# A change to a kernel

A Trainium2 kernel in raw Bass. Each change is traced through the code before it is run; then its result is given, and at the end why.

## The kernel

This version passes the check below. Parts that the changes do not touch are left out, as marked.

~~~python
import concourse.bass as bass
from concourse import mybir
from contextlib import ExitStack
import numpy as np
FP32 = mybir.dt.float32
BF16 = mybir.dt.bfloat16
U32 = mybir.dt.uint32
ALU = mybir.AluOpType
ACT = mybir.ActivationFunctionType
AX = mybir.AxisListType.X
P = 128
B, S, D, DP1 = 8, 512, 256, 4
KD = D // P
NH, HD = 16, 16
# ... lines 15 to 19 left out
TB = S // P
# ... lines 21 to 47 left out
    def __init__(self, eng, sem, base=0):
        self.eng, self.sem, self.base, self.n = eng, sem, base, 0
# ... lines 50 to 63 left out
    def sem(self, name):
        self.used.append(self.nc.alloc_semaphore(f"{self.name}_{name}"))
        return self.used[-1]
# ... lines 67 to 74 left out
def col(env, name, k=0):
    a, n = COLS[name]
    return env.cols[:, a + k:a + k + 1]
class Ahead:
    def __init__(self, region, sem):
        self.region, self.sem, self.at, self.loads = region, sem, 0, []
# ... lines 81 to 94 left out
    def row(self, src):
# ... lines 96 to 110 left out
def pass_constants(nc, env, io):
    a = Area(nc, "const")
    with a.ctx:
# ... lines 114 to 117 left out
        def _(sp):
# ... lines 119 to 123 left out
            blank = env.o[:, 0:2, :].rearrange("p a d -> p (a d)")
            flat = io["diag_parts"].rearrange("c b a x -> (c b a x)").rearrange("(p x) -> p x", p=P)
            sp.dma_start(flat, blank.bitcast(BF16)[:, 0:flat.shape[1]]).then_inc(env.s_blank, 16)
            flat = io["diag"].rearrange("b a x -> (b a x)").rearrange("(p x) -> p x", p=P)
            sp.dma_start(flat, blank[:, 0:flat.shape[1]]).then_inc(env.s_blank, 16)
# ... lines 129 to 292 left out
        self.nc, self.env = nc, env
# ... lines 294 to 301 left out
        nc, env = self.nc, self.env
# ... lines 303 to 309 left out
        nc, env = self.nc, self.env
# ... lines 311 to 325 left out
HALF = NH // 2
# ... lines 327 to 330 left out
def load_stacks(sp, io, m, b, qs, ks, sem, runs=RUNS):
    for at, n in runs:
        rows = slice(0, 2 * HD * n, 2) if at == 0 else slice(2 * HD * (at - 3) + 1, 2 * HD * (at - 3 + n), 2)
        for dst, slot in ((qs, 0), (ks, SLOTS - n)):
            src = io["qk_parts"][m, slot:slot + n, :, bass.ds(1 + TB * b, TB), :].rearrange("c (d h) n t -> (c d) h (n t)", d=HD)
            sp.dma_start(dst[rows, :, :], src).then_inc(sem, 16)
STACKS = 16 * 2 * len(RUNS)
def pass_qkv(nc, env, io):
    a = Area(nc, "qkv")
    ps = env.ps
    with a.ctx:
# ... lines 342 to 365 left out
        def _(sp):
# ... lines 367 to 388 left out
            def class_value_rows():
                sp.wait_ge(env.s_blank, 32)
# ... lines 391 to 513 left out
        def _(pool):
# ... lines 515 to 518 left out
            def class_value():
                ch = Chain(pool, c_v0)
                row = v[0:1, 0, :, :].rearrange("p h d -> p (h d)")
                pool.wait_ge(s_va, 1)
                pool.sem_inc(s_took, 1)
                ch.link(nc.gpsimd.tensor_copy(v0p[:, 0, :], row))
                pool.sem_inc(s_took, 1)
                ch.link(nc.gpsimd.tensor_tensor(v0r[:, :], row, v0p[:, 0, :], ALU.subtract))
# ... lines 527 to 611 left out
class Half:
# ... lines 613 to 616 left out
    def load_stacks(self, sp, io, b, runs=RUNS):
        load_stacks(sp, io, self.n, b, self.qs, self.ks, self.s_stacks, runs)
    def load_values(self, sp, io, b):
        at, f = self.n * HALF * (HD + 1), HALF * (HD + 1)
        sp.dma_start(self.v[:, :, :], io["v_all"][bass.ds(1 + TB * b, TB), :, at:at + f].rearrange("n p f -> p n f"))\
            .then_inc(self.s_values, 16)
class Causal:
# ... lines 624 to 634 left out
    def load_class_values(self, sp, io, runs):
        for at, n in runs:
            for c in range(n):
                for half in range(2):
                    row = NH * (at + c) + HALF * half
                    sp.dma_start(self.vb[row:row + HALF, half, :],
# ... lines 641 to 648 left out
def pass_causal(nc, env, io):
# ... lines 650 to 652 left out
    with a.ctx:
# ... lines 654 to 671 left out
        def weighed(j, kt):
            at = kt * S - kt * (kt - 1) // 2 * P
            return w[:, j, at:at + S - kt * P]
# ... lines 675 to 690 left out
        def _(pe):
# ... lines 692 to 697 left out
            def scores(b, g, kt):
                q = STEPS * b + TB * g + kt
                half, hh = g // 2, HG * (g % 2)
                if kt == 0 and g % 2 == 0:
                    pe.wait_ge(s_stacks[half], STACKS * (b + 1))
                for j in range(HG):
                    last_q, last_j = divmod(HG * q + j - len(BANKS), HG)
                    past(pe, s_p[last_j] if last_j % 2 else s_relu[last_j], last_q + 1)
                    nc.tensor.matmul(ps[:, bank_of(q, j), kt * P:S], halves[half].ks[:, hh + j, kt * P:(kt + 1) * P],
                                     halves[half].qs[:, hh + j, kt * P:S], start=True, stop=True).then_inc(s_sc[j], 1)
# ... lines 708 to 716 left out
            def values(b, g, kt):
                q = STEPS * b + TB * g + kt
                half, hh = g // 2, HG * (g % 2)
                bank = 4 + g % 2
                for j in range(HG):
                    pe.wait_ge(s_p[j], q + 1)
                    last = nc.tensor.matmul(ps[2 * HD * j:2 * HD * j + HD + 1, bank, kt * P:S],
                                            halves[half].v[:, kt, (hh + j) * (HD + 1):(hh + j + 1) * (HD + 1)],
                                            weighed(j, kt), start=False, stop=(kt == TB - 1),
# ... lines 726 to 753 left out
        def _(act):
            def weigh(b, g, kt):
                q = STEPS * b + TB * g + kt
                for j in (0, 2):
                    act.wait_ge(s_sc[j], q + 1)
                    past(act, s_pv, q - TB + 1)
                    nc.scalar.activation(weighed(j, kt), ps[:, bank_of(q, j), kt * P:S], ACT.Relu).then_inc(s_relu[j], 1)
# ... lines 761 to 774 left out
        def _(pool):
            pool.wait_ge(s_const, CONSTS)
            for b in range(0, B):
                for g in range(NG):
                    for kt in range(TB):
                        for j in (0, 2):
                            pool.wait_ge(s_relu[j], STEPS * b + TB * g + kt + 1)
                            nc.gpsimd.tensor_tensor(weighed(j, kt)[:, 0:P], weighed(j, kt)[:, 0:P], causal[:, 0:P],
                                                    ALU.mult).then_inc(s_p[j], 1)
        @block.vector
        def _(dve):
# ... lines 786 to 795 left out
            def weigh(b, g, kt):
                q = STEPS * b + TB * g + kt
                for j in (1, 3):
                    dve.wait_ge(s_sc[j], q + 1)
                    past(dve, s_pv, q - TB + 1)
                    nc.vector.scalar_tensor_tensor(weighed(j, kt), ps[:, bank_of(q, j), kt * P:S], 0.0,
                                                   causal[:, 0:S - kt * P], ALU.max, ALU.mult).then_inc(s_p[j], 1)
# ... lines 803 to 863 left out
    for q, sem in zip(rows, done):
# ... lines 865 to 889 left out
    for q, sem in zip(rows, masked):
# ... lines 891 to 893 left out
    for q, (sem, value) in zip(rows, gaps):
        dve.wait_ge(sem, value)
        q.ch.did(nc.vector.scalar_tensor_tensor(q.val, q.gap, MAGIC, q.val, ALU.add, ALU.add))
    for q, sem in zip(rows, done):
# ... lines 898 to 900 left out
def pass_mlp(nc, env, io):
# ... lines 902 to 905 left out
    with a.ctx:
# ... lines 907 to 1020 left out
        def _(dve):
# ... lines 1022 to 1039 left out
            def round_weights(n):
                if isinstance(n, int) and n == 0:
                    fp4.wait(dve)
                piece = fp4.region[:, bass.ds(PIECE * n, PIECE)]
# ... lines 1044 to 1063 left out
def pass_fp4(nc, env, io):
# ... lines 1065 to 1068 left out
    with a.ctx:
# ... lines 1070 to 1090 left out
        s_wT, s_wc, s_blank = (a.sem(n) for n in ("wT", "wc", "blank"))
# ... lines 1092 to 1098 left out
        def _(sp):
            env.ahead["ssm"].start(sp)
            env.ahead["scan"].start(sp)
            sp.wait_ge(s_blank, 1)
            runs = io["sorted"].rearrange("(p n c) d -> p n (c d)", p=P, c=BLANK)
            n = runs.shape[1] // 3
            zero = env.x[:, 0:BLANK, :].rearrange("p (a c) d -> p a (c d)", a=1)
            for i in range(3):
                sp.dma_start(runs[:, i * n:(i + 1) * n, :], zero.to_broadcast([P, n, BLANK * D])).then_inc(env.s_blank_z, 16)
# ... lines 1108 to 1246 left out
        def _(dve):
            nc.vector.memset(env.x[:, 0:BLANK, :], 0.0).then_inc(s_blank, 1)
# ... lines 1249 to 1284 left out
            for s in range(NT - 3, NT):
                row = (row_h(s, s % 2),)
                normalize_blocks(nc, row, (s_hm,))
                if s < NT - 1:
                    product(s + 1, (s + 1) % 2)
                snap_blocks(dve, nc, row, ((s_hg, s + 1),), (s_hr,))
# ... lines 1291 to 1293 left out
SEQ = 1 + S
# ... lines 1295 to 1474 left out
            def convolve(b):
                n = b + 1
                w = width(b)
                for m in range(MI):
                    ch = Chain(dve, c_dve, 4 + (DC - 1) * (MI * (n - 1) + m)) if w == S else None
                    dve.wait_ge(s_xb, MI * n + m + 1)
                    past(dve, s_xs, MI * (n - 1) + m + 1)
                    wc = [col(env, "w_conv", DC * m + j) for j in range(DC)]
                    if w == B:
                        nc.vector.tensor_scalar(cv[:, m, 0:w], xb[:, m, H:H + w], wc[DC - 1], None, ALU.mult).then_inc(s_cv, 1)
                        continue
                    ch.link(nc.vector.tensor_scalar(cv[:, m, :], xb[:, m, 0:S], wc[0], None, ALU.mult))
                    for j in range(1, DC):
                        ins = nc.vector.scalar_tensor_tensor(cv[:, m, :], xb[:, m, j:j + S], wc[j], cv[:, m, :],
                                                             ALU.mult, ALU.add)
                        if j < DC - 1:
                            ch.link(ins)
                        else:
                            ins.then_inc(s_cv, 1)
            nc.vector.memset(xb[:, :, 0:H - 1], 0.0)
            norm(-1)
            convolve(-1)
            ch = Chain(dve, c_dve)
            for m in range(MI):
                ch.did(nc.vector.tensor_copy(xb[:, m, H - 1:H], xb[:, m, H:H + 1]))
            ch.wait()
            dve.sem_inc(s_xb0, 1)
            norm(0)
            with dve.Fori(1, B) as b:
                norm(b)
                convolve(b - 1)
            convolve(B - 1)
CAP = (NT + 1) * P
NSLOT = 2 * NT + E - 1
ROWS = E * CAP + NSLOT * P
ROUTE = E + E + NT + E * E + NSLOT
GC = E + 2 * NH
BLANK = 5
# ... lines 1513 to 1518 stand in the diff
    T_Z, V, CN, GT = 0, 2, 3, 5
# ... lines 1520 to 1526 stand in the diff
        scan = env.ahead["scan"]
        b_dt, w_out, group = scan.b_dt, scan.w_out, scan.group
        pre = env.ahead["moe"]
        wqk, wv, wg, we, b_g, b_v, route = pre.wqk, pre.wv, pre.wg, pre.we, pre.b_g, pre.b_v, pre.route
        pos, gates = env.pos, env.gates
        base, iota, steps, upto, number = (route[:, i:i + n] for i, n in
                                           ((0, E), (E, E), (2 * E, NT), (2 * E + NT, E * E), (2 * E + NT + E * E, NSLOT)))
        flat_o, flat_x = (x.rearrange("p n d -> p (n d)") for x in (env.o[:, :, :], env.x[:, :, :]))
        t = flat_o[:, 0:8 * SEQ].rearrange("p (n t) -> p n t", n=8)
        ys = flat_o[:, 6 * S * 2:6 * S * 2 + SEQ]
        x = env.planes
        w_b = flat_x[:, 6 * S * 2:6 * S * 2 + B * D].rearrange("p (b d) -> p b d", b=B)
        y0 = a.sb("y0", [P, P])
        bias_q = a.sb("bias_q", [P, KD])
        kq = a.sb("kq", [P, KD, 2, B, NH])
        wgc = a.sb("wgc", [P, KD, B, GC])
        bias_c = a.sb("bias_c", [P, B, GC])
        z = a.sb("zn", [P, NZ, D])
        zT = a.sb("zT", [P, 4, D])
        rest = a.sb("rest", [P, 2, QK_W])
        parts = a.sb("parts", [P, NQ, 2, SLOTS, P], BF16)
        v = a.sb("v", [P, NV, NH, HD + 1])
        lg0 = a.sb("lg0", [P, E])
        top = a.sb("top", [P, NT, E])
        ex = a.sb("ex", [P, NT, E])
        total = a.sb("total", [P, NT])
        share = a.sb("share", [P, NT])
        which = a.sb("which", [P, E], U32)
        chosen = a.sb("chosen", [P, 3, 2, E], BF16)
        place = a.sb("place", [P, 2, E])
        place_f = a.sb("place_f", [P, 2])
        tri = a.sb("tri", [P, 2, P], BF16)
        start = a.sb("start", [1, 3, E], BF16)
        one = a.sb("one", [1, P], BF16)
        full = a.sb("full", [1, E, NT])
        blocks = a.sb("blocks", [1, 3, E])
        order = a.sb("order", [1, E, E])
        room = env.heads.room
        after = room.rearrange("p a t -> p (a t)")[0:1, 0:2 * NSLOT * E].rearrange("p (n j e) -> p n j e", n=2, e=E)
        slot_f = a.sb("slot_f", [1, 3, NSLOT])
        slot_row = a.sb("slot_row", [1, NSLOT], U32)
        slot_e = a.sb("slot_e", [1, NSLOT], U32)
        b_rep = a.sb("b_rep", [P, E, D])
        zs_6 = a.sb("zs", [P, NS, D])
        zs = [zs_6[:, i, :] for i in range(NS)] + [zT[:, i, :] for i in range(NY - NS)]
        y = [z[:, i, :] for i in range(NY)]
        staged = zs_6.rearrange("p n d -> p (n d)")
        wT = staged[:, 0:8 * P].rearrange("p (w k i) -> p w k i", w=2, k=KD)
        b_qk = staged[:, 8 * P:12 * P].rearrange("p (n q) -> p n q", n=4)
        zsT = room[:, 2, :].rearrange("p (n d) -> p n d", n=2)
        w_now = room[:, 0:2, :].rearrange("p n (k d) -> p n k d", k=KD)
        st = a.sb("st", [P, 2, 2, 6])
        mv = a.sb("mv", [P, 2, 2, 2])
        rs = a.sb("rs", [P, 2, 2])
        ve = a.sb("ve", [P, 2, 2])
        nm = a.sb("nm", [P, 2, 2])
        no = a.sb("no", [P, 1])
        warm = a.sb("warm", [P, 1])
        bias_4 = a.sb("bias_4", [P, 4])
        s_u, s_e, s_l, s_m, s_a, s_ys, s_y0, s_h0, s_mm, s_h, c_dve = (
            a.sem(n) for n in ("u", "e", "l", "m", "a", "ysc", "y0s", "h0", "mm", "h", "c_dve"))
        s_fold, s_kq, s_kq0, s_in, s_wT, s_wTs, s_M, s_wg, s_bc, s_q0 = (
            a.sem(n) for n in ("fold", "kqs", "kq0", "in", "wTp", "wTs", "M", "wgs", "bcs", "q0"))
        s_stat, s_rs, s_z, c_ln, c_rs = (a.sem(n) for n in ("stat", "rss", "zs_", "c_ln", "c_rs"))
        s_T, s_zT, s_g, s_mx, s_ex, s_qk, s_v, s_p0, s_rest, s_p1, s_p2, s_va = (
# ... lines 1592 to 1598 stand in the diff
        U, ABS, EX, LN1, DEL, M, AA, AABS = range(8)
        BX, HS = U, ABS
        def live(s):
            return 0 <= s < NT
        def members(p):
            return (0,) if p < 0 else (2 * p + 1, 2 * p + 2)
        def pair_of(s):
            return (s - 1) // 2
        def part_at(u, c, n):
            return parts[:, u, n % 2, c if n < 2 else SLOTS - 1 - c, :]
        def bias_of(n):
            return bias_q[:, n:n + 1] if n < 2 else col(env, "bk1", n - 2)
        @block.sync
        def _(sp):
            sp.dma_start(b_rep[:, :, :].rearrange("p e d -> p (e d)"),
                         io["b_experts"].rearrange("e d -> (e d)").rearrange("(a n) -> a n", a=1).to_broadcast([P, E * D]))\
                .then_inc(s_in, 16)
            def values_out(s):
                sp.wait_ge(s_va, s + 1)
                sp.dma_start(io["v_all"][s], v[:, s % NV, :, :].rearrange("p h d -> p (h d)")).then_inc(s_vout[s % NV], 16)
            def parts_out(s):
                u = (s - 1) % NQ
                sp.wait_ge(s_p2, s)
                sp.dma_start(io["qk_parts"][:, :, :, s, :].rearrange("m j p t -> p (m j) t"),
                             parts[:, u, :, :, :].rearrange("p m j t -> p (m j) t")).then_inc(s_out[u], 16)
            values_out(0)
            for s in range(1, NT - 2):
                values_out(s)
                parts_out(s)
                if s == 12:
                    sp.wait_ge(s_ys, 2)
                    for w in range(NQ):
                        sp.wait_ge(s_out[w], 16 * 2)
                    for w in range(NV):
                        sp.wait_ge(s_vout[w], 16 * 2)
                    env.heads.load_class(sp, io)
                if s >= 12 and s % 4 == 0 and s < 28:
                    env.heads.load_piece(sp, io, 0, 0, 0, (s - 12) // 4)
            sp.wait_ge(s_slots, 1)
            for i in range(NZ):
                sp.wait_ge(s_scat[i], 32 * ((NT - i + NZ - 1) // NZ))
            sp.wait_ge(s_wTs, 2)
            for j in range(NSLOT):
                if j == NS:
                    for s in (NT - 2, NT - 1):
                        values_out(s)
                        parts_out(s)
                    sp.wait_ge(s_qk, NT - 1)
                    sp.wait_ge(s_v, NT)
                row = sp.value_load(slot_row[0:1, j:j + 1], min_val=0, max_val=ROWS - P)
                past(sp, s_dT, j - NY + 1)
                sp.dma_start(zs[j % NY], io["sorted"][bass.ds(row, P), :]).then_inc(s_zs[j % NY], 16)
# ... lines 1651 to 1658 stand in the diff
                sp.wait_ge(s_vout[w], 16 * ((NT + NV - 1 - w) // NV))
        @block.tensor
        def _(pe):
            pe.wait_ge(s_fold, 1)
            nc.tensor.matmul(ps[:, CN, 0:E], one[:, :], start[:, 0, :], start=True, stop=False, skip_group_check=True)
            nc.tensor.matmul(ps[:, GT, 64:64 + 2 * E], one[:, :], start[:, 1:3, :].rearrange("p n e -> p (n e)"),
                             start=True, stop=True, skip_group_check=True)
            for w in range(2):
                for k in range(KD):
                    for i in range(KD):
                        last = nc.tensor.transpose(ps[:, (6, 7)[w], (KD * k + i) * P:(KD * k + i + 1) * P],
                                                   wqk[:, i, (2 * w + k) * P:(2 * w + k + 1) * P], env.ident[:, :])
                last.then_inc(s_wT, 1)
            def carry(p):
                if p == 1:
                    pe.wait_ge(s_wTs, 2)
                past(pe, s_h, p - 1)
                for i in range(2):
                    at = 1 + ((2 * p + i) % TB) * P
                    last = nc.tensor.matmul(ps[:, Y[p % 2], i * D:(i + 1) * D], ys[:, at:at + P], w_b[:, 2 * p // TB, :],
                                            start=True, stop=True)
                last.then_inc(s_mm, 1)
            def transposes(s):
                pe.wait_ge(s_z, s + 1)
                past(pe, s_zT, s)
                for k in range(KD):
                    last = nc.tensor.transpose(ps[:, T_Z, k * P:(k + 1) * P], z[:, s % NZ, k * P:(k + 1) * P], env.ident[:, :])
                last.then_inc(s_T, 1)
            def gate(s):
                pe.wait_ge(s_zT, s + 1)
                past(pe, s_chosen, s)
                past(pe, s_place, s - 1)
                if s == 1:
                    pe.wait_ge(s_wg, KD)
                    pe.wait_ge(s_bc, 1)
                b, width = (0, E) if s == 0 else ((s - 1) // TB, GC)
                for k in range(KD):
                    last = nc.tensor.matmul(ps[:, GT, 0:width], zT[:, s % 4, k * P:(k + 1) * P], wgc[:, k, b, 0:width],
# ... lines 1697 to 1785 left out
            def turn(j):
                pe.wait_ge(s_zs[j % NY], 16 * (j // NY + 1))
                past(pe, s_dz, j - 1)
                for k in range(KD):
                    last = nc.tensor.transpose(ps[:, D_T[j % 2], k * P:(k + 1) * P], zs[j % NY][:, k * P:(k + 1) * P],
                                               env.ident[:, :])
                last.then_inc(s_dT, 1)
            def expert(j):
                pe.wait_ge(s_dz, j + 1)
                pe.wait_ge(s_dW, j + 1)
                past(pe, s_y, j - 1)
# ... lines 1797 to 1799 left out
                last.then_inc(s_dM, 1)
# ... lines 1801 to 1806 left out
        def _(act):
# ... lines 1808 to 1863 left out
            act.wait_ge(s_slots, 1)
            for j in range(NSLOT):
                e = act.value_load(slot_e[0:1, j:j + 1], min_val=0, max_val=E - 1)
                past(act, s_dM, j - NW + 1)
                nc.scalar.copy(w_now[:, j % NW, :, :].rearrange("p k d -> p (k d)"),
                               we[:, bass.ds(e, 1), :].rearrange("p a f -> p (a f)")).then_inc(s_dW, 1)
        @block.gpsimd
        def _(pool):
# ... lines 1872 to 1886 left out
            def scatter(s):
                pool.wait_ge(s_place, s + 1)
                for j in range(2):
                    nc.gpsimd.indirect_dma_start(io["sorted"], bass.IndirectOffsetOnAxis(ap=pos[:, s, j:j + 1], axis=0),
# ... lines 1891 to 1893 left out
            pool.wait_ge(env.s_blank_z, 48)
# ... lines 1895 to 1903 left out
            pool.wait_ge(s_slots, 1)
            for j in range(NSLOT - LAST):
                row = pool.value_load(slot_row[0:1, j:j + 1], min_val=0, max_val=ROWS - P)
                pool.wait_ge(s_y, j + 1)
                nc.gpsimd.dma_start(io["sorted"][bass.ds(row, P), :], y[j % NY]).then_inc(s_yout[j % NY], 16)
            for i in range(NY):
                pool.wait_ge(s_yout[i], 16 * ((NSLOT - LAST - i + NY - 1) // NY))
        @block.vector
        def _(dve):
# ... lines 1913 to 1944 left out
            nc.vector.tensor_tensor(ys, t[:, HS, :], x[:, Z_IN, :], ALU.mult).then_inc(s_ys, 1)
            dve.wait_ge(s_ys, 1)
            nc.vector.tensor_scalar(y0[:, 0:B], group, ys[:, 0:1], None, ALU.mult).then_inc(s_ys, 1)
# ... lines 1948 to 2015 left out
            def slots():
# ... lines 2017 to 2038 left out
                nc.vector.tensor_scalar(slot_row[:, :], slot_f[:, 1, :], float(P), None, ALU.mult).then_inc(s_slots, 1)
                dve.wait_ge(s_slots, 1)
# ... lines 2041 to 2048 left out
            def turned(j):
                dve.wait_ge(s_dT, j + 1)
                past(dve, s_dM, j - 1)
                nc.vector.tensor_copy(zsT[:, j % 2, :], ps[:, D_T[j % 2], 0:D]).then_inc(s_dz, 1)
            def result(j):
# ... lines 2054 to 2056 left out
                dve.wait_ge(s_dM, j + 1)
                past(dve, s_yout[j % NY], 16 * (j // NY))
                nc.vector.tensor_tensor(y[j % NY], ps[:, D_Y[j % 2], 0:D],
                                        b_rep[:, bass.ds(e, 1), :].rearrange("p a d -> p (a d)"), ALU.add).then_inc(s_y, 1)
# ... lines 2061 to 2063 left out
            for i in range(NT + 4):
# ... lines 2065 to 2081 left out
                if i - 2 == NT - 1:
                    slots()
# ... lines 2084 to 2091 left out
VW = HALF * (HD + 1)
LOADED = STACKS + 16
class Heads:
    def __init__(self, env, keep):
# ... lines 2096 to 2107 left out
        self.s_load, self.s_w = keep.sems("load", 4), keep.sem("heads_w")
    def load(self, sp, io, b, half, buf):
        load_stacks(sp, io, half, b, self.qs[:, buf, :, :], self.ks[:, buf, :, :], self.s_load[buf])
        sp.dma_start(self.v[:, buf, :, :], io["v_all"][bass.ds(1 + TB * b, TB), :, half * VW:(half + 1) * VW]
# ... lines 2112 to 2138 left out
def slots():
    for s in range(UNITS + 2):
        yield Slot(s)
def pass_attend(nc, env, io):
# ... lines 2143 to 2149 left out
    SC, MX, CTX, MISC = 0, RING, 2 * RING, 2 * RING + 1
    with a.ctx:
# ... lines 2152 to 2185 left out
            a.sem(n) for n in ("msc", "mxs", "nm", "A", "AT", "np", "D1", "P", "pss", "B", "PT", "C", "t2", "D",
                               "ocs", "oo"))
        s_sc, s_p = (a.sems(n, HG) for n in ("sc", "p"))
        land = env.early[0][:, 0:8 * D].rearrange("p (n d) -> p n d", n=8)
        s_land, s_e, s_e1 = a.sems("land", 8), a.sem("e"), a.sem("e1")
        s_pv, s_ctxs, s_t, s_n, s_o, c_max, c_cls, c_div, s_cw, s_took, s_zero, s_cls, s_out, c_parts = (
            a.sem(n) for n in ("pv", "ctxs", "t", "n", "os", "c_max", "c_cls", "c_div", "cws", "took", "zero",
                               "cls", "out", "c_parts"))
        block = a.block()
        STEPS = 2 * TB
        def weighed(j, k):
            return (w_a, w_b)[k // 2 % 2][:, j, k % 2, :]
        @block.sync
        def _(sp):
            def store(b):
                sp.wait_ge(s_o, NG * b + NG)
                sp.sem_inc(s_took, 1)
                sp.dma_start(io["out"][bass.ds(b, 1), 1:S + 1, :].rearrange("a (t p) d -> p (a t) d", p=P),
                             env.h[:, bass.ds(1 + TB * b, TB), :]).then_inc(s_out, 16)
            def class_rows():
                sp.wait_ge(env.s_blank, 32)
                for half in range(2):
                    sp.dma_start(io["diag"][:, half, :].rearrange("b (h x) -> b h x", h=HALF)[:, :, 0:HD + 1],
                                 v0[:, half * VW:(half + 1) * VW].rearrange("b (h d) -> b h d", d=HD + 1)).then_inc(s_diag, 16)
                sp.wait_ge(s_v0p, 1)
                for c in range(3):
                    for half in range(2):
                        sp.dma_start(io["diag_parts"][c, :, half, :].rearrange("b (h x) -> b h x", h=HALF)[:, :, 0:HD + 1],
                                     v0p[:, c, half * VW:(half + 1) * VW].rearrange("b (h d) -> b h d", d=HD + 1))\
                            .then_inc(s_diag, 16)
                sp.wait_ge(s_diag, 128)
                sp.wait_ge(s_zero, 1)
                for at, n in GROUPS:
                    for c in range(n):
                        sp.dma_start(vb[at + HALF * c:at + HALF * (c + 1), :, :, :].rearrange("h b a x -> h (b a) x"),
                                     io["diag_parts"][c, :, :, 0:HALF * HALF * 2 * HD]
                                     .rearrange("b a (h x) -> h (b a) x", h=HALF)).then_inc(s_vb, 16)
                sp.dma_start(vbd[:, :, :, :, :].rearrange("h b a g d -> h (b a) (g d)"),
# ... lines 2224 to 2229 stand in the diff
            for x in slots():
                if x.has(1):
                    u = x.half(1)
                    sp.wait_ge(s_np, x.n(1) + 1)
                    past(sp, s_pv, STEPS * (x.n(1) - 1))
                    sp.sem_inc(s_took, 1)
                    for c in range(3):
                        sp.dma_start(qs[R + c:R + c + 1, x.buf(1), :, :], nparts[NR:NR + HALF, c, :]).then_inc(s_nmd[u], 16)
                if x.has(2) and (x.i is not None or x.s + 2 < UNITS):
                    sp.wait_ge(s_pv, STEPS * (x.n(2) + 1))
                    sp.sem_inc(s_took, 1)
                    heads.load(sp, io, x.b(-2), x.half(2), x.buf(2))
                if x.has(1):
                    sp.wait_ge(s_oc, x.n(1) + 1)
                    sp.sem_inc(s_took, 1)
                    sp.dma_start(io["o_cls"][bass.ds(x.b(1), 1), u * HALF * HD:(u + 1) * HALF * HD],
                                 oc[:, :, :].rearrange("p h d -> p (h d)")).then_inc(s_oo, 16)
                if x.follows() and x.half(3) == 1:
                    store(x.b(3))
            sp.wait_ge(s_oo, 16 * UNITS)
            sp.dma_start(cls[:, :], io["o_cls"]).then_inc(s_clsin, 16)
            store(B - 1)
            sp.wait_ge(s_cls, 1)
            sp.dma_start(io["out"][:, 0, :], env.h[0:B, 0, :]).then_inc(s_out, 16)
            sp.wait_ge(s_out, 16 * (B + 1))
        @block.tensor
        def _(pe):
            pe.wait_ge(s_prod, 1)
            for half in range(2):
                for m in range(KD):
                    last = nc.tensor.matmul(ps[0:HALF, MISC, half * B:(half + 1) * B],
                                            env.head_mask[:, m, half * HALF:(half + 1) * HALF], prod[:, m, :],
                                            start=(m == 0), stop=(m == KD - 1))
            last.then_inc(s_self, 1)
            def max_scores(x, h, t):
                i = TB * h + t
                if i == 0:
                    pe.wait_ge(s_load[x.buf(0)], LOADED * (x.turn(0) + 1))
# ... lines 2268 to 2277 left out
            def scores(x, k, j):
# ... lines 2279 to 2282 left out
                g, kt = k // TB, k % TB
# ... lines 2284 to 2290 left out
                nc.tensor.matmul(ps[:, SC + i % RING, :], ks[:, x.buf(2), HG * g + j, kt * P:(kt + 1) * P],
                                 qs[:, x.buf(2), HG * g + j, :], start=True, stop=True).then_inc(s_sc[j], 1)
            def class_values(n, b, half, k):
                g, kt = k // TB, k % TB
                if kt == 0:
# ... lines 2296 to 2302 left out
            def values(n, half, buf, k):
                g, kt = k // TB, k % TB
                for j in range(HG):
                    pe.wait_ge(s_p[j], STEPS * n + k + 1)
                    last = nc.tensor.matmul(ps[2 * HD * j:2 * HD * j + HD + 1, CTX, :],
                                            v[:, buf, kt, (HG * g + j) * (HD + 1):(HG * g + j + 1) * (HD + 1)],
                                            weighed(j, k), start=False, stop=(kt == TB - 1),
# ... lines 2310 to 2352 left out
            for x in slots():
# ... lines 2354 to 2357 left out
                        if j == 1 and k % TB == 2 and x.has(2):
                            class_values(x.n(2), x.b(2), x.half(2), k - 2)
                        if j == 3 and k % 2 == 0:
                            if k and x.has(2):
                                values(x.n(2), x.half(2), x.buf(2), k - 2)
                                values(x.n(2), x.half(2), x.buf(2), k - 1)
                            if k == 0 and x.follows():
                                values(x.n(3), x.half(3), x.buf(3), STEPS - 2)
                                values(x.n(3), x.half(3), x.buf(3), STEPS - 1)
                        if x.has(0):
                            max_scores(x, k, j)
                        if x.has(2):
                            scores(x, k, j)
            end = Slot(UNITS - 1)
            values(end.n(0), end.half(0), end.buf(0), STEPS - 2)
            values(end.n(0), end.half(0), end.buf(0), STEPS - 1)
            turn(2 * UNITS - 1, 1, s_n, 2 * UNITS - 1)
        @block.scalar
        def _(act):
            def take(group, parity):
                act.wait_ge(s_pv, TB * (group + 1))
                past(act, s_t, group - 1)
                nc.scalar.copy(ctx[:, parity, :], ps[:, CTX, :]).then_inc(s_ctxs, 1)
            def class_work(x, k):
                c, u = x.n(1), x.half(1)
                if k == 1 and x.has(1):
                    act.wait_ge(s_A, c + 1)
                    past(act, s_D1, c)
                    nc.scalar.copy(turned, ps[:, MISC, :]).then_inc(s_AT, 1)
                if k == 2 and x.has(1):
                    act.wait_ge(s_AT, c + 1)
                    past(act, s_cwp, c)
                    nc.scalar.activation(cw[:, :], turned[0:CR, :], ACT.Exp)
                    nc.scalar.activation(cwp[:, u, :], turned[0:CR, :], ACT.Exp).then_inc(s_cw, 1)
                if k == 3 and x.has(1):
                    act.wait_ge(s_D1, c + 1)
                    past(act, s_B, c)
                    past(act, s_t2, c)
# ... lines 2396 to 2405 stand in the diff
                        for j in range(HG):
                            if j == 3 and k == 0 and x.follows():
                                take(2 * x.n(2) - 1, 1)
                            if j == 3 and k == 4:
                                take(2 * x.n(2), 0)
                            if j == 3:
                                class_work(x, k)
                            act.wait_ge(s_sc[j], q + 1)
                            nc.scalar.activation(weighed(j, k), ps[:, SC + (HG * k + j) % RING, :], ACT.Exp)\
                                .then_inc(s_p[j], 1)
                    if not x.has(2):
                        class_work(x, k)
                    if k == 4 and x.has(1):
                        act.wait_ge(s_B, c + 1)
                        past(act, s_C, c)
                        nc.scalar.copy(pT[:, :, :], ps[:, MISC, 0:TB * HALF].rearrange("p (t h) -> p t h", h=HALF))\
                            .then_inc(s_PT, 1)
            take(2 * UNITS - 1, 1)
        @block.gpsimd
        def _(pool):
            def add(group, parity, b, g):
                pool.wait_ge(s_n, group + 1)
                pool.wait_ge(s_e, TB * (b + 1))
                pool.sem_inc(s_took, 1)
                rows = bass.ds(1 + TB * b, TB)
                hs = env.h[:, rows, HG * HD * g:HG * HD * (g + 1)]
                nc.gpsimd.tensor_tensor(hs, hs, o[:, parity, :, :], ALU.add).then_inc(s_o, 1)
            def parts(x):
                c = x.n(1)
                ch = Chain(pool, c_parts, 3 * c)
                pool.wait_ge(s_AT, c + 1)
                if x.i is not None or c >= 1:
                    pool.wait_ge(s_nmd[1 - x.half(1)], 48 * (x.b(2) + 1))
                past(pool, s_o, 2 * x.n(2) - 1)
                pool.sem_inc(s_took, 1)
                minus = turned[SPLIT, :]
                rest, p = nrest[SPLIT, :], [nparts[SPLIT, i, :] for i in range(3)]
                ch.link(nc.gpsimd.tensor_copy(p[0], minus))
# ... lines 2444 to 2463 left out
            def class_sides(x):
                pool.wait_ge(s_mm, x.n(1) + 1)
                pool.sem_inc(s_took, 1)
                rows = bass.ds(TB * x.b(1), TB)
                at = E + x.half(1) * HALF
                for r, n in GROUPS:
                    last = nc.gpsimd.tensor_tensor(
                        side[:, :, r:r + HALF * n].rearrange("p t (a h) -> p t a h", a=n),
                        env.cs[:, rows, at:at + HALF].rearrange("p t (a h) -> p t a h", a=1).to_broadcast([P, TB, n, HALF]),
                        mm[:, :, :].rearrange("p t (a h) -> p t a h", a=1).to_broadcast([P, TB, n, HALF]), ALU.subtract)
                last.then_inc(s_nm, 1)
            ORDER = list(range(1, NT)) + [0]
            def fetch(i):
                s = ORDER[i]
                past(pool, s_e, i - 3)
                for j in range(2):
                    at = 2 * (i % 4) + j
                    nc.gpsimd.indirect_dma_start(land[:, at, :], None, io["sorted"],
                                                 bass.IndirectOffsetOnAxis(ap=env.pos[:, s, j:j + 1], axis=0))\
                        .then_inc(s_land[at], 16)
            def combine(i):
                s, at = ORDER[i], 2 * (i % 4)
                ch = Chain(pool, s_e1, 2 * i)
                for j in range(2):
                    pool.wait_ge(s_land[at + j], 16 * (i // 4 + 1))
                pool.sem_inc(s_took, 1)
                ch.link(nc.gpsimd.tensor_tensor(land[:, at:at + 2, :], land[:, at:at + 2, :],
                                                env.gates[:, s, :].rearrange("p (j a) -> p j a", a=1).to_broadcast([P, 2, D]),
                                                ALU.mult))
                pool.sem_inc(s_took, 1)
                ch.link(nc.gpsimd.tensor_tensor(env.h[:, s, :], env.h[:, s, :], land[:, at, :], ALU.add))
                pool.sem_inc(s_took, 1)
                nc.gpsimd.tensor_tensor(env.h[:, s, :], env.h[:, s, :], land[:, at + 1, :], ALU.add).then_inc(s_e, 1)
            ch = Chain(pool, c_v0)
            pool.wait_ge(s_w, 32)
            pool.sem_inc(s_took, 1)
            ch.link(nc.gpsimd.tensor_copy(v0p[:, 0, :], v0))
            pool.sem_inc(s_took, 1)
            ch.link(nc.gpsimd.tensor_tensor(v0r[:, :], v0, v0p[:, 0, :], ALU.subtract))
            pool.sem_inc(s_took, 1)
            ch.link(nc.gpsimd.tensor_copy(v0p[:, 1, :], v0r[:, :]))
            pool.sem_inc(s_took, 1)
            nc.gpsimd.tensor_tensor(v0p[:, 2, :], v0r[:, :], v0p[:, 1, :], ALU.subtract).then_inc(s_v0p, 1)
            pool.wait_ge(s_v0p, 1)
# ... lines 2508 to 2513 stand in the diff
                    parts(x)
                    class_weights(x)
                owed = [i for i in (2 * x.s, 2 * x.s + 1) if i < NT]
                for i in owed:
                    fetch(i)
                if x.follows():
                    add(2 * x.n(2) - 1, 1, x.b(3), 2 * x.half(3) + 1)
                for i in owed:
                    if x.follows():
                        pool.wait_ge(s_o, 2 * x.n(2))
                    elif x.s == 0:
                        pool.wait_ge(s_one, 1)
                    past(pool, s_e, i)
                    pool.sem_inc(s_took, 1)
                    combine(i)
                pool.wait_ge(s_e, min(2 * x.s + 2, NT))
                pool.sem_inc(s_took, 1)
                if x.has(2):
                    add(2 * x.n(2), 0, x.b(2), 2 * x.half(2))
            end = Slot(UNITS - 1)
            add(2 * UNITS - 1, 1, end.b(0), 2 * end.half(0) + 1)
        @block.vector
        def _(dve):
            nc.vector.memset(side[:, :, :], 0.0)
            nc.vector.tensor_tensor(prod[:, :, :], env.qk0[:, 0:2, :], env.qk0[:, 2:4, :], ALU.mult).then_inc(s_prod, 1)
            dve.wait_ge(s_self, 1)
            nc.vector.tensor_copy(own_s[:, :, :].rearrange("h a b -> h (a b)"), ps[0:HALF, MISC, 0:2 * B])
            def largest(x):
                unit = x.n(0)
                dve.wait_ge(s_mx, MAXIMA * (unit + 1))
                past(dve, s_A, unit)
                rows = bass.ds(TB * x.b(0), TB)
                at = E + x.half(0) * HALF
                env.take_wait_dve()
                nc.vector.tensor_tensor(mm[:, :, :], mx[:, :, :], env.cs[:, rows, at:at + HALF], ALU.max).then_inc(c_max, 1)
                dve.wait_ge(c_max, unit + 1)
                env.take_wait_dve()
                nc.vector.tensor_scalar(side[:, :, NR:NR + HALF], mm[:, :, :], -1.0, None, ALU.mult)
                nc.vector.tensor_copy(side[:, :, KR:KR + HALF], env.cs[:, rows, NH + at:NH + at + HALF]).then_inc(s_mm, 1)
            CL = 2 + 1 + 1
            def class_max(x):
# ... lines 2555 to 2559 left out
                ch.link(nc.vector.tensor_tensor(m1[:, 1:2], m1[:, 0:1], own_s[:, x.half(1), bass.ds(x.b(1), 1)], ALU.max))
# ... lines 2561 to 2573 left out
            def class_divide(x):
# ... lines 2575 to 2578 left out
                row = ps[0:1, MISC, 0:VW].rearrange("p (h d) -> p h d", d=HD + 1)
                ch.link(nc.vector.reciprocal(rc[:, :], row[:, :, HD:HD + 1].rearrange("p h a -> p (h a)")))
                nc.vector.tensor_tensor(oc[:, :, :], row[:, :, 0:HD],
# ... lines 2582 to 2592 left out
            for x in slots():
# ... lines 2594 to 2624 left out
def build(nc, io):
    keep = Area(nc, "keep")
    with keep.ctx:
        env = Lasting()
        env.h = keep.sb("h", [P, NT, D])
        env.x = keep.sb("x", [P, NT, D])
        env.o = keep.sb("o", [P, NT, D])
        env.ident = keep.sb("ident", [P, P])
        env.cols = keep.sb("cols", [P, NCOLS])
        env.ones = keep.sb("ones", [P, P])
        env.mhalf = keep.sb("mhalf", [P, 1])
        env.eps = keep.sb("eps", [P, 1])
        env.qk0 = keep.sb("qk0", [P, 4, B])
        env.kbd = keep.sb("kbd", [P, KD, NH])
        env.head_mask = keep.sb("head_mask", [P, KD, NH])
        env.gap = keep.sb("gap", [P, 1])
        env.ps = keep.ctx.enter_context(nc.psum_tensor("ps", [P, 8, 512], FP32))
        env.gap_pool = keep.sb("gap_pool", [P, 1])
        def take_wait_dve():
            nc.vector.memset(env.gap[0:1, :], 0.0)
        def take_wait_pool():
            nc.gpsimd.tensor_tensor(env.gap_pool[:, :], env.eps[:, :], env.eps[:, :], ALU.add)
        env.take_wait_dve, env.take_wait_pool = take_wait_dve, take_wait_pool
        env.early = [keep.sb("early0", [P, 6400]), keep.sb("early1", [P, 5400])]
        env.ahead = {}
        for name, region in (("qkv", 0), ("mlp", 1), ("fp4", 0), ("ssm", 1), ("scan", 1), ("moe", 0)):
            env.ahead[name] = Ahead(env.early[region], keep.sem(f"w_{name}"))
        w = env.ahead["qkv"]
        w.wqk, w.wv = [w.matrix(io["wqT"]), w.matrix(io["wkT"])], w.matrix(io["wvT"])
        w.bv = w.rows(io["bv"])
        w = env.ahead["mlp"]
        w.wo, w.f1, w.f2 = w.matrix(io["woT"]), w.matrix(io["ff1T"]), w.matrix(io["ff2T"])
        w.bo, w.b2 = w.row(io["bo"]), w.row(io["ff2_b"])
        w = env.ahead["fp4"]
        w.wn = [w.matrix(io["w_gate"]), w.matrix(io["w_up"]), w.matrix(io["w_down"])]
        w = env.ahead["ssm"]
        w.w_in, w.w_pr, w.b_z = w.matrix(io["w_inT"]), w.matrix(io["w_prT"]), w.rows(io["b_z"])
        env.ahead["scan"].at = w.at
        w = env.ahead["scan"]
        w.b_dt, w.w_out, w.group = w.rows(io["b_dt"]), w.rows(io["w_outT"]), w.rows(io["group"])
        w = env.ahead["moe"]
        w.wqk, w.wv = w.matrix(io["W_qkv"][:, 0:2 * D]), w.matrix(io["W_qkv"][:, 2 * D:3 * D])
        w.wg = w.matrix(io["W_gate"])
        at = w.at
        for e in range(E):
            w.matrix(io["W_experts"][e])
        w.we = env.early[0][:, at:w.at].rearrange("p (e f) -> p e f", e=E)
        w.b_g, w.b_v, w.route = w.row(io["b_gate"]), w.row(io["b_v1"]), w.row(io["route"])
        w.tri = w.rows(io["tri"])
        at = w.at
        env.pos = env.early[0][:, at:at + 2 * NT].bitcast(U32).rearrange("p (s j) -> p s j", j=2)
# ... lines 2676 to 2682 stand in the diff
                env.causal = Causal(nc)
                with env.causal.area.ctx:
                    env.causal.reserve()
                    pass_qkv(nc, env, io)
                    pass_causal(nc, env, io)
            elif step is not pass_causal:
                step(nc, env, io)
PASSES = [pass_constants, pass_tokens, pass_qkv, pass_causal, pass_mlp, pass_fp4, pass_ssm_in, pass_experts, pass_attend]
def kernel(**inputs):
    import numpy as _np
    import concourse.bacc as _bacc
    from concourse import mybir as _mybir
    from concourse.bass_utils import run_bass_kernel_spmd as _run
    nc = _bacc.Bacc("TRN2", target_bir_lowering=False, num_devices=1)
    i = {k: _np.asarray(v) for k, v in inputs.items()}
    def cols(v):
        return v.reshape(-1, P).T
    def row(name):
        return i[name].reshape(1, -1)
    def by_element(v):
        return v.reshape(v.shape[:-1] + (2, HALF, HD)).swapaxes(-1, -2).reshape(v.shape)
    sent = {
        "xk": i["x"].reshape(B * TB, P, KD, P, DP1).transpose(0, 3, 4, 2, 1).reshape(B * TB, P, DP1 * KD, P),
        "cls_tok": i["cls_tok"],
        "ident": _np.eye(P, dtype=_np.float32),
        "wsT": i["L0_tok_weighted_sum"].T,
        "head_mask": by_element(_np.kron(_np.eye(NH, dtype=_np.float32), _np.ones((1, HD), _np.float32))).T,
        "row_pick": _np.kron(_np.eye(P, B, dtype=_np.float32), _np.ones((1, NH), _np.float32)),
        "own": _np.kron(_np.eye(NH, dtype=_np.float32), _np.ones((1, HD + 1), _np.float32)),
        "causal": _np.concatenate([_np.triu(_np.ones((P, P), _np.float32)), _np.ones((P, S - P), _np.float32)], axis=1),
        "wqT": by_element(i["L0_attn_wq"].T),
        "wkT": by_element(i["L0_attn_wk"].T),
        "wvT": i["L0_attn_wv"].T,
        "bv": row("L0_attn_bv"),
        "woT": i["L0_attn_wo"].T,
        "bo": row("L0_attn_bo"),
        "ff1T": i["L0_attn_ff1_w"].T,
        "ff2T": i["L0_attn_ff2_w"].T,
        "ff2_b": row("L0_attn_ff2_b"),
# ... lines 2722 to 2735 left out
        "b_gate": row("L1_ffn_b_gate"),
# ... lines 2737 to 2743 left out
        "sf_b": row("L0_attn_sf_b"),
# ... lines 2745 to 2751 left out
    arrays, io = {}, {}
# ... lines 2753 to 2755 left out
        io[name] = nc.dram_tensor(f"in_{name}", a.shape, _mybir.dt.from_np(a.dtype), kind="ExternalInput").ap()
# ... lines 2757 to 2761 left out
def scratch(nc, io):
# ... lines 2763 to 2768 left out
    io["sorted"] = nc.dram_tensor("sorted", (ROWS, D), FP32, kind="Internal").ap()
    io["cls_parts"] = nc.dram_tensor("cls_parts", (3, NH, NT - 1, P), BF16, kind="Internal").ap()
~~~

## The check

Each version is built for the chip and then run in the instruction-level simulator with its race detector on. The run must end, and the outputs must be finite and agree with the reference within bounds. A version can fail by a data race, a semaphore race, a deadlock, NaN or inf, wrong values, a read of memory that it has not written, or a refusal by the build. The simulator fills memory that was never written with NaN and refuses most reads of bytes that still belong to an earlier tile.

## Change 1, to the kernel above

~~~diff
--- before.py
+++ after.py
@@ -1513,6 +1513,7 @@
 def projected(i):
     lag = 1 if i < 8 else 2 if i < 16 else 3
     return None if i in (8, 16) or not 0 <= i - lag < NT else i - lag
+LAST_BLOCKS = 10
 def pass_experts(nc, env, io):
     a = Area(nc, "moe")
     ps = env.ps
@@ -1520,7 +1521,7 @@
     QK, Y = (1, 6), (4, 7)
     D_T, D_Y = (T_Z, GT), (7, CN)
     NZ, NW, NY, NV, NQ, NS = 10, 2, 10, 4, 3, 6
-    LAST = 4
+    LAST = LAST_BLOCKS
     IOTA, ZERO = slice(64, 64 + E), slice(64 + E, 64 + E + 2)
     NP = B * TB // 2
     with a.ctx:
@@ -1592,7 +1593,7 @@
             a.sem(n) for n in ("T", "zTs", "gs", "mx", "exs", "qk", "vs", "p0", "rests", "p1", "p2", "va"))
         s_lg, s_chosen, s_count, s_place, s_all, s_n, c_g, c_p, c_n = (
             a.sem(n) for n in ("lgs", "chosens", "count", "places", "all", "n", "c_g", "c_p", "c_n"))
-        s_slots, s_dT, s_dz, s_dW, s_dM, s_y, s_last = (a.sem(n) for n in ("slots", "dT", "dz", "dW", "dM", "ys", "last"))
+        s_slots, s_dT, s_dz, s_dW, s_dM, s_y = (a.sem(n) for n in ("slots", "dT", "dz", "dW", "dM", "ys"))
         s_out, s_vout, s_scat, s_zs, s_yout = (a.sems("out", NQ), a.sems("vout", NV), a.sems("scat", NZ), a.sems("zin", NY),
                                                a.sems("yout", NY))
         block = a.block()
@@ -1651,8 +1652,7 @@
             for j in range(NSLOT - LAST, NSLOT):
                 row = sp.value_load(slot_row[0:1, j:j + 1], min_val=0, max_val=ROWS - P)
                 sp.wait_ge(s_y, j + 1)
-                sp.dma_start(io["sorted"][bass.ds(row, P), :], y[j % NY]).then_inc(s_last, 16)
-            sp.wait_ge(s_last, 16 * LAST)
+                sp.dma_start(io["sorted"][bass.ds(row, P), :], y[j % NY]).then_inc(env.s_last, 16)
             for w in range(NQ):
                 sp.wait_ge(s_out[w], 16 * ((NT - 1 - w + NQ - 1) // NQ))
             for w in range(NV):
@@ -2224,6 +2224,7 @@
                              io["diag"][:, :, 0:HALF * VW].rearrange("b a (h x) -> h (b a) x", h=HALF)).then_inc(s_vb, 16)
             heads.load(sp, io, 0, 1, 1)
             sp.wait_ge(s_w, 32)
+            sp.wait_ge(env.s_last, 16 * LAST_BLOCKS)
             class_rows()
             heads.load(sp, io, 1, 0, 2)
             heads.load(sp, io, 1, 1, 3)
@@ -2396,10 +2397,10 @@
                     nc.scalar.activation(m1[:, 3:4], own_s[:, u, bass.ds(x.b(1), 1)], ACT.Exp, bias=m1[:, 2:3])\
                         .then_inc(s_ps, 1)
                     nc.scalar.activation(pc[:, :], turned[KR:KR + HALF, :], ACT.Exp, bias=m1[:, 2:3]).then_inc(s_P, 1)
+            act.wait_ge(env.s_last, 16 * LAST_BLOCKS)
             for x in slots():
                 c, u = x.n(1), x.half(1)
                 for k in range(STEPS):
-                    kt = k % TB
                     if x.has(2):
                         q = STEPS * x.n(2) + k
                         past(act, s_pv, q - 3)
@@ -2508,6 +2509,7 @@
             pool.sem_inc(s_took, 1)
             nc.gpsimd.memset(vb[:, :, :, :], 0.0).then_inc(s_zero, 1)
             nc.gpsimd.memset(ks[R:R + 3, :, :, :], 1.0).then_inc(s_one, 1)
+            pool.wait_ge(env.s_last, 16 * LAST_BLOCKS)
             for x in slots():
                 if x.has(1):
                     class_sides(x)
@@ -2676,7 +2678,7 @@
         env.gates = env.early[0][:, at + 2 * NT:at + 4 * NT].rearrange("p (s j) -> p s j", j=2)
         env.heads = Heads(env, keep)
         env.cs = env.early[1][:, env.heads.end:env.heads.end + (NT - 1) * GC].rearrange("p (n c) -> p n c", c=GC)
-        env.s_blank, env.s_blank_z = keep.sem("blank"), keep.sem("blank_z")
+        env.s_blank, env.s_blank_z, env.s_last = keep.sem("blank"), keep.sem("blank_z"), keep.sem("last")
         env.planes = env.x.rearrange("p n d -> p (n d)")[:, BLANK * D:BLANK * D + 5 * SEQ].rearrange("p (n t) -> p n t", n=5)
         for step in PASSES:
             if step is pass_qkv:
~~~

### Trace

1. The hunks, in order.
 - Hunk 1 adds the module constant `LAST_BLOCKS = 10`.
 - Hunk 2 sets `LAST` in `pass_experts` from 4 to 10. It touches the split of the `sorted` stores between the gpsimd queue and the sync queue, and the ring `y` of NY = 10 tiles.
 - Hunk 3 drops the local semaphore `s_last`.
 - Hunk 4 makes the sync stores increment `env.s_last` and removes the wait at the end of the pass.
 - Hunk 5 adds a wait for 160 on sync in `pass_attend`, before `class_rows()`.
 - Hunk 6 adds the same wait on scalar before its slot loop and drops `kt`.
 - Hunk 7 adds it on gpsimd before its slot loop.
 - Hunk 8 allocates `env.s_last` in `keep`.

2. Names. `LAST_BLOCKS` stands at module level, so both passes see it. `env.s_last` is created before `for step in PASSES`, hence before either user. The tuple in hunk 3 now has six names on the left and six strings. The scalar slot loop from `for k in range(STEPS)` down to the `activation` uses `k`, `q`, `j`, `x` and never `kt`, so the deletion is harmless. Closed.

3. Ring reuse with LAST = 10. `result(j)` waits `past(dve, s_yout[j % NY], 16 * (j // NY))`, that is, for all earlier stores of slot `j % 10`. Only gpsimd increments `s_yout`, for `j < NSLOT - LAST`. Is a store now missing that a later result waits for?
 - NT = 33, from 8·512/128 + 1, and NSLOT = 66 + E - 1. E is not printed as a number. With E = 8 as a trial, NSLOT = 73 and gpsimd stores blocks 0 to 62.
 - First trips: `result(0)` to `result(9)` wait for 0. `result(10)` waits for slot 0 at 16, supplied by block 0.
 - Middle: `result(35)` waits for slot 5 at 48, supplied by blocks 5, 15, 25.
 - First of the last ten: `result(63)` waits for slot 3 at 96. Blocks 3, 13, ..., 53 are six stores, 96.
 - Last: `result(72)` waits for slot 2 at 112. Blocks 2, 12, ..., 62 are seven stores, 112.
 - In general j - 10 is at most NSLOT - 11, below NSLOT - LAST. The value 10 is exactly the limit; 11 would hang. Closed by `range(NSLOT - LAST)` together with NY = 10.

4. The gpsimd closing waits. With 63 stores, slot i is waited at `16 * ((63 - i + 9) // 10)`: slots 0 to 2 at 112, slots 3 to 9 at 96. These match the counts in step 3. Closed.

5. Sync as a carrier of more stores. Could sync block on its stores while a load that feeds them is still to be issued? The load loop runs through all `NSLOT` first. Its final load waits `past(sp, s_dT, 63)`, reached by `turn(62)`, which needs earlier loads and the result pipeline. That pipeline's store waits are served by gpsimd alone. Only after the loads does sync wait `s_y` at 64 to 73, each produced by vector without any need of `env.s_last`. No cycle.

6. The shared semaphore. Ten DMAs in flight increment `env.s_last` by 16 each. The Trainium skill's DMA page warns that with several DMAs on one semaphore a partial count does not say which has landed. All three waits ask for `16 * LAST_BLOCKS` = 160, the full total of `range(NSLOT - 10, NSLOT)`. No printed line clears or reuses it, and it lives in `keep`. An early pass of the wait is impossible.

7. Readers of `sorted` in the next pass. The reader is `fetch(i)`: `indirect_dma_start(land[:, at, :], None, io["sorted"], ...)` on gpsimd. Its first call sits inside `for x in slots()`, behind the new `pool.wait_ge(env.s_last, 160)`. Gpsimd's own 63 stores were already waited for at the end of `pass_experts`. All rows have landed before the first gather. The `land` writes go to `env.early[0]`, which is not a source of the pending stores. Closed.

8. Sources of the pending stores. `y = [z[:, i, :] ...]` and `z = a.sb("zn", [P, NZ, D])` belongs to the area `moe`, whose context ends with the pass. Ten stores cover all ten slots, 10240 bytes per partition. `pass_attend` allocates its own tiles while these reads may be in flight. Is every new write over those bytes ordered?
 - Before `z` stand `y0` (512 B), `bias_q` (8 B), `kq` (2048 B), `wgc` and `bias_c`. `z` therefore begins several KiB into the area, about 6 KiB with the trial E = 8.
 - Scalar's large tiles `w_a` and `w_b` hold HG × 2 × S elements per partition. Every scalar write in the printed stream comes after `act.wait_ge(env.s_last, 160)`. Covered wherever they lie.
 - Gpsimd writes inside its slot loop are covered. `v0p`, `v0r`, `vb` and `ks[R:R + 3]` are written before the wait.
 - Sync's DMA writes into `vb` and `vbd` in `class_rows()` are behind the wait. `heads.load(sp, io, 0, 1, 1)` is before it, but targets the lasting `env.heads`, not the freed area.
 - Vector has no wait at all: `nc.vector.memset(side[:, :, :], 0.0)`, then `prod`, `own_s`, and later `mm` in `largest`, whose first trip depends on `s_mx` and not on `env.s_last`.

9. Does any of those early targets share bytes with `z`? The allocation lines of `pass_attend` are left out, so the address of `side`, `prod`, `own_s`, `mm`, `vb` or `v0p` cannot be formed. If one falls in the 10 KiB of `z`, the fault is a race of a compute write against a DMA read. The printed waits are selective: they stand ahead of the scalar tiles, of `vbd` and of the gpsimd loop, and after the gpsimd preamble. That fits a layout in which the large tiles lie over `z`, but it does not prove it.

10. Correction to step 8 on later vector writes. Those fed by scalar or by gpsimd loop work, such as `o` from `ctx`, inherit the wait through `s_ctxs`, since scalar's `take` runs after it. Only the early vector targets stay open, and they are small beside `w_a`, `w_b` and `vbd`: `side` needs TB × about 128 floats, about 2 KiB, and the others less.

11. Other freed buffers. `zs` is read by engines and has no pending DMA at the end: the loads of `zs` are awaited by `turn(j)` through `s_zs`. `slot_row` is read into a register before the store is issued. `parts` and `v` keep their waits on `s_out` and `s_vout`. Only `y` outlives the pass.

12. Deadlock across passes. The three waits in `pass_attend` depend only on stores already issued by sync in the earlier pass. Sync itself meets its wait after issuing them. The rest of its stream is unchanged, and the waits precede the slot loops, so no cycle forms. Engine waits on a semaphore are legal on sync, scalar and gpsimd.

13. Weighing. The counts, the ring limit, the names and the `sorted` reads all close. The riskiest new access is the next pass's writing of the bytes of `z` while ten stores still read them. It closes for scalar by `act.wait_ge(env.s_last, 16 * LAST_BLOCKS)`, for the gpsimd loop and for `class_rows()` by their waits, and stays open for the early vector and gpsimd tiles whose addresses are not printed. No printed line shows an overlap. The forecast is a pass, with a data race as the one real alternative.

Verdict before the run: it passes the check (chance of passing: 62 in 100).

### Result

The version passed the check.

## Why change 1 passed

A near version deadlocked:

~~~text
DeadlockException: Deadlock detected!
simulate(): machine quiescent with 5 timeline(s) still parked — deadlock:
  The program has branches, so an instruction said to be still to come may never run.
  Core 0: DVE is stuck at I-33888 (FusedRegOps, just before kernel.py:2059): moe_yout9 (Sem203) is 80 and must be >= 96. Everything found on this core that adds to it has run; PL I-22041 (DMACopy, kernel.py:1908) is the last in program order.
[cut]
~~~

From that version to this one:

~~~diff
--- before.py
+++ after.py
@@ -1514,5 +1514,5 @@
     lag = 1 if i < 8 else 2 if i < 16 else 3
     return None if i in (8, 16) or not 0 <= i - lag < NT else i - lag
-LAST_BLOCKS = 14
+LAST_BLOCKS = 10
 def pass_experts(nc, env, io):
     a = Area(nc, "moe")
~~~

The easiest break is the `y` ring. `result(j)` waits `past(dve, s_yout[j % NY], 16 * (j // NY))`, and only gpsimd raises `s_yout`, in `for j in range(NSLOT - LAST)`. The rule, from the code: block j - 10 must be a gpsimd store, so LAST may be at most NY = 10.

The near version's message fixes the numbers. Vector stands at `moe_yout9` 80, needing 96, which is block 69. Five stores (9, 19, 29, 39, 49) give 80, and block 59 belongs to sync. With LAST = 14, gpsimd stopping after block 58 gives NSLOT = 73. Sync stores block 59 only onto `env.s_last`, so nothing can supply the missing 16.

With `LAST_BLOCKS = 10`, gpsimd stores blocks 0 to 62. The last result, 72, needs seven stores in slot 2 (2 to 62), which is 112, and gets them.

The deferred completion is also kept right. `fetch` reads `sorted` only after `pool.wait_ge(env.s_last, 16 * LAST_BLOCKS)`, the full 160. The DMA page says only a full count shows that data has landed. Reuse of the freed `z` bytes was clean in the race detector; the addresses are not printed, so what separates the early vector and gpsimd writes from them is not shown.

On a chip. No chip run of this version is shown, and a pass in the simulator leaves that open.

The trace in hindsight. The forecast was right. Step 3 decided it: it found 10 to be the exact limit, and its trial E = 8 and NSLOT = 73 are borne out by the message. Its claim that 11 would hang is not run, but the same count supports it: block 62 would be missing for `result(72)`.

Step 10 is false in "Only the early vector targets stay open": gpsimd's `v0p`, `v0r` and `vb` writes also precede its wait, as step 8 says. Step 8's "Vector has no wait at all" holds for waits on `env.s_last` only: the printed stream has `dve.wait_ge(s_self, 1)` and a wait on `s_mx`.

Steps 9 and 10 rested on unseen allocations and guessed sizes. The pass settles that doubt for the simulator alone.

To carry over. When trailing stores of a ring move to another queue and semaphore, check that every store a later ring reuse waits for still raises the old semaphore: here the number moved may not exceed the ring length NY.
